# A change to a kernel

A Trainium2 kernel in Tile for eight cores. Each change is traced through the code before it is run; then its result is given, and at the end why.

## The inputs

From the reference program:

~~~python
kernel_name = 'mk_adj_preln_d2_adj_r2_2fbaab'
_drawn_inputs = setup_float32
def setup_float32(seed: int=0):
    np.random.seed(seed)
    _w = jnp.asarray
    def _rec_inputs():
        import jax
        import jax.numpy as jnp
        _gk = jax.random.key(0)
        x = -0.0005207 + 1.001 * jax.random.normal(jax.random.fold_in(_gk, 1), (4096, 128), jnp.float32)
        _a = jax.random.bernoulli(jax.random.fold_in(_gk, 2), 0.00390625, (4096, 4096))
        _a = jnp.logical_or(_a, jnp.swapaxes(_a, -1, -2))
        _a = jnp.logical_or(_a, jnp.eye(4096, dtype=bool))
        _af = _a.astype(jnp.float32)
        _af = _af * jax.random.uniform(jax.random.fold_in(_gk, 3), (4096, 4096), jnp.float32, 0.05, 5.41998)
        adj = _af
        return (x, adj)
    x, adj = _rec_inputs()
    def _L0_gnn_setup():
        import jax, jax.numpy as jnp
        import numpy as np
        N = 4096
        C = 128
        key = jax.random.key(0)
        k1, k2, k3 = jax.random.split(key, 3)
        x = jax.random.normal(k1, (N, C), dtype=jnp.float32)
        evals = jax.random.uniform(k2, (N,), dtype=jnp.float32)
        evecs = jax.random.normal(k3, (N, N), dtype=jnp.float32)
        t = jnp.ones((1,), dtype=jnp.float32)
        return {'x': x, 'evals': evals, 'evecs': evecs, 't': t}
    _L0_gnn_all = _L0_gnn_setup()
    _L0_gnn_in = {k: v for k, v in _L0_gnn_all.items() if k in ('evals', 't')}
    del _L0_gnn_all
    def _L1_gnn_setup():
        import jax, jax.numpy as jnp
        import numpy as np
        N = 4096
        D = 128
        CUTOFF = 1.0
        MU = 1.0
        SIGMA = 0.5
        def sensitivity(r, mu, sigma):
            return jnp.exp(-(1.0 / r - 1.0 / mu) ** 2 / (2.0 * sigma * sigma))
        key = jax.random.key(0)
        k_z, k_d, k_w = jax.random.split(key, 3)
        z = jax.random.normal(k_z, (N, D), dtype=jnp.float32)
        dist_matrix = jax.random.uniform(k_d, (N, N), dtype=jnp.float32) * 2.0 + 0.05
        W = jax.random.normal(k_w, (D, D), dtype=jnp.float32)
        B = jnp.zeros((D,), dtype=jnp.float32)
        return {'z': z, 'dist_matrix': dist_matrix, 'W': W, 'B': B}
    _L1_gnn_all = _L1_gnn_setup()
    _L1_gnn_in = {k: v for k, v in _L1_gnn_all.items() if k in ('W', 'B')}
    del _L1_gnn_all
    return {'x': x, 'adj': adj, 'L0_gnn_evals': _L0_gnn_in['evals'], 'L0_gnn_t': _L0_gnn_in['t'], 'L1_gnn_W': _L1_gnn_in['W'], 'L1_gnn_B': _L1_gnn_in['B']}
def setup_float32(seed=0):
    import zlib
    import numpy as np
    out = dict(_drawn_inputs(seed))
    spreads = {'L1_gnn_B': (0.0, 0.8)}
    factors = {'L1_gnn_W': 8.0}
    for name, (base, spread) in spreads.items():
        noise = np.random.default_rng([zlib.crc32(name.encode()), seed]).standard_normal(out[name].shape)
        drawn = base * np.exp(spread * noise) if base else spread * noise
        out[name] = jnp.asarray(drawn.astype(out[name].dtype))
    for name, factor in factors.items():
        out[name] = (out[name] * factor).astype(out[name].dtype)
    return out
def setup_inputs():
    return {k: jnp.asarray(v).astype(jnp.bfloat16) for k, v in setup_float32(0).items()}
~~~

## The kernel

This version passes the check below.

~~~python
import math
import concourse.bass as bass
from concourse import mybir
from concourse.masks import make_identity
AF = mybir.ActivationFunctionType
ALU = mybir.AluOpType
bf = mybir.dt.bfloat16
f16 = mybir.dt.float16
f32 = mybir.dt.float32
i16 = mybir.dt.int16
CH = ("core_a", "core_b", "hbm")
GROUPS = [list(range(8))]
SQ2 = math.sqrt(2.0)
ACT_EVAC = (1, 3, 5)
def input_shard_spec():
    return {"x": (CH, None), "adj": (CH, None)}
def kernel(tc, ins, outs):
    nc = tc.nc
    x, adj, ev, t, W, B = (ins[k] for k in ("x", "adj", "L0_gnn_evals", "L0_gnn_t", "L1_gnn_W", "L1_gnn_B"))
    out = outs[0]
    with tc.sbuf_pool(name="sb", bufs=1) as sb, tc.psum_pool(name="ps", bufs=1) as ps, tc.manual_schedule():
        rcv = [sb.tile([128, 8, 128], bf, name=f"rcv{i}") for i in range(4)]
        yall = [sb.tile([128, 8, 128], bf, name=f"yall{i}") for i in range(4)]
        mall = [sb.tile([128, 8, 128], bf, name=f"mall{b}") for b in range(4)]
        G = [sb.tile([128, 8, 256], bf, name=f"G{i}") for i in range(2)]
        shared = [a[:] for a in rcv + yall + mall + G]
        av = adj.rearrange("(p j) (g k) -> g p j k", j=4, g=8)
        A = [sb.tile([128, 4, 512], bf, name=f"A{g}") for g in range(8)]
        E = sb.tile([8, 512], bf, name="E")
        nc.scalar.dma_start(out=E[:], in_=ev.rearrange("(g m) -> g m", g=8))
        tb = sb.tile([128, 1], bf, name="tb")
        nc.scalar.dma_start(out=tb[:], in_=t.rearrange("(o n) -> o n", o=1).to_broadcast([128, 1]))
        nc.sync.dma_start(out=A[0][:, 0:2], in_=av[0][:, 0:2])
        xs = sb.tile([128, 4, 128], bf, name="xs")
        nc.sync.dma_start(out=xs[:], in_=x.rearrange("(p j) c -> p j c", p=128))
        nc.sync.dma_start(out=A[0][:, 2:4], in_=av[0][:, 2:4])
        for g in range(1, 4):
            nc.sync.dma_start(out=A[g][:], in_=av[g])
        Ws = sb.tile([128, 128], bf, name="Ws")
        nc.sync.dma_start(out=Ws[:], in_=W[:, :])
        Bs = sb.tile([1, 128], bf, name="Bs")
        nc.sync.dma_start(out=Bs[:], in_=B.rearrange("(o n) -> o n", o=1))
        for g in range(4, 8):
            nc.sync.dma_start(out=A[g][:], in_=av[g])
        ident = sb.tile([128, 128], bf, name="ident")
        make_identity(nc, ident[:])
        ones = sb.tile([1, 128], bf, name="ones")
        nc.vector.memset(ones[:], 1.0)
        mhalf = sb.tile([128, 4], f32, name="mhalf")
        nc.vector.memset(mhalf[:], -0.5)
        m2 = sb.tile([128, 1], f32, name="m2")
        nc.vector.memset(m2[:], -SQ2)
        nln2 = sb.tile([128, 1], f32, name="nln2")
        nc.vector.memset(nln2[:], -math.log(2.0))
        nc.scalar.preload_act_table_set("exp_and_others")
        warm = ps.tile([128, 512], f32, name="warm", tag="acc3", bufs=1)
        def keep_warm(n):
            for i in range(n):
                nc.tensor.matmul(warm[:, 0:128], lhsT=ident[:], rhs=ident[:], start=True, stop=True)
        keep_warm(19)
        mv1 = sb.tile([128, 4, 2], f32, name="mv1")
        st1 = sb.tile([128, 4, 6], f32, name="st1")
        for j in range(4):
            nc.vector.bn_stats(st1[:, j], xs[:, j])
        for j in range(4):
            nc.vector.bn_aggr(mv1[:, j], st1[:, j])
        negt = sb.tile([128, 1], f32, name="negt")
        nc.vector.tensor_scalar(negt[:], tb[:], 1e-8, -1.0, op0=ALU.max, op1=ALU.mult)
        ep = ps.tile([128, 4, 8], bf, name="ep", tag="s1", bufs=2)
        for b in range(4):
            nc.tensor.transpose(ep[:, b], E[:].rearrange("g (i b) -> g b i", b=4)[:, b], ident[0:8, 0:8])
        coef = sb.tile([128, 4, 8], f32, name="coef")
        nc.scalar.activation(coef[:], ep[:], AF.Exp, scale=negt[:], bias=nln2[:])
        ve1 = sb.tile([128, 4], f32, name="ve1")
        nc.vector.tensor_scalar(ve1[:], mv1[:, :, 1], 1e-5, None, op0=ALU.add)
        rs1 = sb.tile([128, 4], f32, name="rs1")
        nc.gpsimd.tensor_tensor(rs1[:], ve1[:], mhalf[:], op=ALU.pow)
        h = sb.tile([128, 4, 128], bf, name="h")
        tmp1 = sb.tile([128, 2, 128], f32, name="tmp1")
        nmr = sb.tile([128, 4], f32, name="nmr")
        def norm1():
            nc.vector.scalar_tensor_tensor(nmr[:], mv1[:, :, 0], -1.0, rs1[:], op0=ALU.mult, op1=ALU.mult)
            for j in range(2, 4):
                nc.scalar.activation(h[:, j], xs[:, j], AF.Relu, scale=rs1[:, j : j + 1], bias=nmr[:, j : j + 1])
            for j in range(2):
                nc.vector.tensor_scalar(tmp1[:, j], xs[:, j], mv1[:, j, 0:1], rs1[:, j : j + 1], op0=ALU.subtract, op1=ALU.mult)
            nc.vector.tensor_scalar(h[:, 0:2], tmp1[:], 0.0, None, op0=ALU.max)
        AT = [sb.tile([128, 4, 4, 128], bf, name=f"AT{g}") for g in range(8)]
        Wt = [sb.tile([128, 2, 8, 2, 128], bf, name=f"Wt{gp}") for gp in range(4)]
        q = [sb.tile([128, 8, 4, 128], f16, name=f"q{gp}") for gp in range(4)]
        S1 = [sb.tile([128, 8, 128], bf, name=f"S1{i}") for i in range(4)]
        def blk(g, j, b):
            return A[g][:, j].rearrange("p (i b) -> p b i", b=4)[:, b]
        def masked(g):
            return Wt[g // 2][:, g % 2].rearrange("p a b c -> p (a b c)")
        def transposes(g):
            for half in range(2):
                nb, nj = (4, 2) if g == 0 else (2, 4)
                b0, j0 = (0, 2 * half) if g == 0 else (2 * half, 0)
                tp = ps.tile([128, nb, nj, 128], bf, name="tp", tag="tp", bufs=2)
                for b in range(nb):
                    for j in range(nj):
                        nc.tensor.transpose(tp[:, b, j], blk(g, j0 + j, b0 + b), ident[:])
                nc.vector.tensor_scalar(AT[g][:, b0 : b0 + nb, j0 : j0 + nj], tp[:], 2.0, None, op0=ALU.mult)
                if g == 0:
                    keep_warm(6)
        def weights1(g):
            nc.vector.tensor_scalar(masked(g).bitcast(i16), AT[g][:].rearrange("p a b c -> p (a b c)").bitcast(i16), 16383, None, op0=ALU.bitwise_and)
            nc.scalar.activation(q[g // 2][:, 4 * (g % 2) : 4 * (g % 2) + 4].rearrange("p a b c -> p (a b c)"), masked(g), AF.Abs_reciprocal_sqrt, scale=0.5, bias=2e-5)
        def square(g, jh, eng):
            v = q[g // 2][:, 4 * (g % 2) : 4 * (g % 2) + 4, 2 * jh : 2 * jh + 2].rearrange("p a b c -> p a (b c)")
            eng.tensor_tensor(v, v, v, op=ALU.mult)
        def stage1(g):
            s1 = ps.tile([128, 4, 128], f32, name="s1", tag="s1", bufs=2)
            for b in range(4):
                for j in range(4):
                    nc.tensor.matmul(s1[:, b], lhsT=blk(g, j, b), rhs=h[:, j], start=(j == 0), stop=(j == 3))
            dst = S1[g // 2][:, 4 * (g % 2) : 4 * (g % 2) + 4]
            if g in ACT_EVAC:
                for b in range(4):
                    nc.scalar.mul(dst[:, b], s1[:, b], coef[:, b, g : g + 1])
            else:
                nc.vector.tensor_tensor(dst, s1[:], coef[:, :, g].unsqueeze(2).to_broadcast([128, 4, 128]), op=ALU.mult)
        acc = [ps.tile([128, 128], f32, name=f"acc{j}", tag=f"acc{j}", bufs=1) for j in range(4)]
        yown = [sb.tile([128, 128], bf, name=f"yown{i}") for i in range(4)]
        Bb = sb.tile([128, 128], f32, name="Bb")
        x1 = sb.tile([128, 4, 128], f32, name="x1")
        with tc.collective(replica_groups=GROUPS, shared_outs=shared, sems=14) as cc:
            sem = iter(cc.sems)
            def scatter(i):
                s = next(sem)
                n = cc.remote_dma_broadcast_einops(rcv[i][:], S1[i][:], remote_sem=s, rearrange="R p S f -> S p R f")
                cc.wait_inc(s, n, acquire=[rcv[i][:]])
            def gather(dst, src):
                s = next(sem)
                n = cc.remote_dma_broadcast_einops(dst[:], src, remote_sem=s, repeat="R p f -> S p R f")
                cc.wait_inc(s, n, acquire=[dst[:]])
            def reduce(i):
                red = ps.tile([128, 128], f32, name="red", tag="s1", bufs=2)
                for s in range(8):
                    nc.tensor.matmul(red[:], lhsT=ident[:], rhs=rcv[i][:, s], start=(s == 0), stop=(s == 7))
                nc.vector.tensor_copy(yown[i][:], red[:])
                gather(yall[i], yown[i][:])
            def stage2(i, j):
                for idx in range(8):
                    nc.tensor.matmul(acc[j][:], lhsT=AT[2 * i + idx // 4][:, idx % 4, j], rhs=yall[i][:, idx], start=False, stop=(i == 3 and idx == 7))
            def soft(jh, gp):
                nc.scalar.activation(Wt[gp][:, jh], q[gp][:, :, 2 * jh : 2 * jh + 2], AF.Derivative_Erf, scale=SQ2, bias=m2[:])
            st2 = sb.tile([128, 4, 6], f32, name="st2")
            mv2 = sb.tile([128, 4, 2], f32, name="mv2")
            ve2 = sb.tile([128, 4], f32, name="ve2")
            rs2 = sb.tile([128, 4], f32, name="rs2")
            hr = sb.tile([128, 4, 128], bf, name="hr")
            hT = sb.tile([128, 4, 128], bf, name="hT")
            msg = sb.tile([128, 4, 128], bf, name="msg")
            hp, mp = {}, {}
            def ln_a(j):
                nc.vector.bn_stats(st2[:, j], acc[j][:])
            def ln_b(j):
                nc.vector.bn_aggr(mv2[:, j], st2[:, j])
            def ln_c(j):
                nc.vector.tensor_scalar(hr[:, j], acc[j][:], mv2[:, j, 0:1], 0.0, op0=ALU.subtract, op1=ALU.max)
                nc.vector.tensor_scalar(ve2[:, j : j + 1], mv2[:, j, 1:2], 1e-5, 4 / math.pi, op0=ALU.add, op1=ALU.mult)
                nc.gpsimd.tensor_tensor(rs2[:, j : j + 1], ve2[:, j : j + 1], mhalf[:, 0:1], op=ALU.pow)
            def ln_d(j):
                hp[j] = ps.tile([128, 128], bf, name="hp", tag="tp", bufs=2)
                nc.tensor.transpose(hp[j][:], hr[:, j], ident[:])
            def ln_e(j):
                nc.vector.tensor_copy(hT[:, j], hp[j][:])
            def ln_f(j):
                mp[j] = ps.tile([128, 128], f32, name="mp", tag="s1", bufs=2)
                nc.tensor.matmul(mp[j][:], lhsT=hT[:, j], rhs=Ws[:], start=True, stop=True)
            def ln_g(j):
                nc.vector.scalar_tensor_tensor(msg[:, j], mp[j][:], rs2[:, j : j + 1], Bb[:], op0=ALU.mult, op1=ALU.add)
                gather(mall[j], msg[:, j])
                nc.vector.tensor_copy(x1[:, j], acc[j][:])
            V, P = nc.vector, nc.gpsimd
            transposes(0)
            norm1()
            weights1(0)
            transposes(1)
            stage1(0)
            weights1(1)
            square(0, 0, P)
            transposes(2)
            weights1(2)
            for j in range(4):
                nc.tensor.matmul(acc[j][:], lhsT=ident[:], rhs=xs[:, j], start=True, stop=False)
            for g in range(3, 8):
                transposes(g)
                stage1(g - 2)
                if g == 4:
                    scatter(0)
                if g == 6:
                    scatter(1)
                weights1(g)
                square(g - 2, 0, P)
                if g == 6:
                    reduce(0)
            stage1(6)
            stage1(7)
            scatter(2)
            scatter(3)
            reduce(1)
            bp = ps.tile([128, 128], f32, name="bp", tag="s1", bufs=2)
            nc.tensor.matmul(bp[:], lhsT=ones[:], rhs=Bs[:], start=True, stop=True)
            for j in range(4):
                stage2(0, j)
            square(6, 0, V)
            reduce(2)
            square(7, 0, V)
            nc.vector.tensor_scalar(Bb[:], bp[:], math.sqrt(math.pi) / 2, None, op0=ALU.mult)
            stage2(1, 0)
            stage2(1, 1)
            reduce(3)
            stage2(1, 2)
            stage2(1, 3)
            for g in range(4):
                square(g, 1, V)
            for jh in range(2):
                for gp in range(4):
                    soft(jh, gp)
            stage2(2, 0)
            stage2(2, 1)
            stage2(3, 0)
            ln_a(0)
            stage2(3, 1)
            ln_b(0)
            ln_a(1)
            ln_c(0)
            stage2(2, 2)
            ln_d(0)
            ln_b(1)
            ln_e(0)
            ln_c(1)
            stage2(3, 2)
            ln_f(0)
            ln_a(2)
            ln_d(1)
            ln_g(0)
            ln_b(2)
            ln_e(1)
            ln_c(2)
            stage2(2, 3)
            ln_f(1)
            stage2(3, 3)
            ln_d(2)
            ln_g(1)
            ln_a(3)
            ln_e(2)
            ln_b(3)
            ln_f(2)
            ln_c(3)
            ln_g(2)
            ln_d(3)
            ln_e(3)
            ln_f(3)
            ln_g(3)
            for g in range(4, 8):
                square(g, 1, V)
            acc3 = [ps.tile([128, 128], f32, name=f"acc3{j}", tag=f"acc{j}", bufs=1) for j in range(4)]
            def w3(g, b, j):
                return Wt[g // 2][:, j // 2, 4 * (g % 2) + b, j % 2]
            for jh in range(2):
                if jh == 0:
                    order = [(g, b) for b in range(4) for g in range(8)]
                else:
                    order = [(g, b) for g in range(8) for b in range(4)]
                for i, (g, b) in enumerate(order):
                    for j in (2 * jh, 2 * jh + 1):
                        nc.tensor.matmul(acc3[j][:], lhsT=w3(g, b, j), rhs=mall[b][:, g], start=(i == 0), stop=(i == 31))
                res = sb.tile([128, 2, 128], bf, name=f"res{jh}")
                for e in range(2):
                    nc.vector.tensor_tensor(res[:, e], acc3[2 * jh + e][:], x1[:, 2 * jh + e], op=ALU.add)
                gather(G[jh], res[:].rearrange("p j c -> p (j c)"))
                nc.sync.dma_start(out=out.rearrange("(r p j) c -> p r j c", p=128, j=4)[:, :, 2 * jh : 2 * jh + 2], in_=G[jh][:].rearrange("p r (j c) -> p r j c", j=2))
~~~

## The check

Each version is built for the chip and then run in the instruction-level simulator with its race detector on. The run must end, and the outputs must be finite and agree with the reference within bounds. A version can fail by a data race, a semaphore race, a deadlock, NaN or inf, wrong values, a read of memory that it has not written, or a refusal by the build. The simulator fills memory that was never written with NaN and refuses most reads of bytes that still belong to an earlier tile. Tile gives a tile its slot at its first write; tiles of one tag take their slots in the order in which the code first writes them, while other ready work may be reordered; a deadlock over slots is found when the kernel is built.

## Change 1, to the kernel above

~~~diff
--- before.py
+++ after.py
@@ -2,6 +2,8 @@
 import concourse.bass as bass
 from concourse import mybir
 from concourse.masks import make_identity
+from concourse.libnrt import CoreAddress
+from concourse.replica_groups import get_dma_mask_from_physical, logical_to_physical_core_id
 AF = mybir.ActivationFunctionType
 ALU = mybir.AluOpType
 bf = mybir.dt.bfloat16
@@ -71,6 +73,7 @@
             nc.tensor.transpose(ep[:, b], E[:].rearrange("g (i b) -> g b i", b=4)[:, b], ident[0:8, 0:8])
         coef = sb.tile([128, 4, 8], f32, name="coef")
         nc.scalar.activation(coef[:], ep[:], AF.Exp, scale=negt[:], bias=nln2[:])
+        nc.scalar.preload_act_table_set("abs_reciprocal_sqrt_and_small")
         ve1 = sb.tile([128, 4], f32, name="ve1")
         nc.vector.tensor_scalar(ve1[:], mv1[:, :, 1], 1e-5, None, op0=ALU.add)
         rs1 = sb.tile([128, 4], f32, name="rs1")
@@ -135,6 +138,16 @@
                 s = next(sem)
                 n = cc.remote_dma_broadcast_einops(dst[:], src, remote_sem=s, repeat="R p f -> S p R f")
                 cc.wait_inc(s, n, acquire=[dst[:]])
+            def to_rank0(dst, src):
+                s = next(sem)
+                for arm in tc.SwitchCoreId([mybir.EngineType.Pool]):
+                    rank = arm.logical % 8
+                    phys = [logical_to_physical_core_id(arm.logical - rank + r, arm.node_id_4) for r in range(8)]
+                    root = CoreAddress.from_physical(phys[0])
+                    mask = [get_dma_mask_from_physical(p, phys[0]) for p in phys]
+                    cc.remote_dma(dst[:, rank], src, remote_sem=s, pid=root.pnc, routing_id=root.rid, dma_engine_mask=mask[rank])
+                    if rank == 0:
+                        cc.wait_inc(s, sum(bin(m).count("1") for m in mask), acquire=[dst[:]])
             def reduce(i):
                 red = ps.tile([128, 128], f32, name="red", tag="s1", bufs=2)
                 for s in range(8):
@@ -272,5 +285,5 @@
                 res = sb.tile([128, 2, 128], bf, name=f"res{jh}")
                 for e in range(2):
                     nc.vector.tensor_tensor(res[:, e], acc3[2 * jh + e][:], x1[:, 2 * jh + e], op=ALU.add)
-                gather(G[jh], res[:].rearrange("p j c -> p (j c)"))
+                to_rank0(G[jh], res[:].rearrange("p j c -> p (j c)"))
                 nc.sync.dma_start(out=out.rearrange("(r p j) c -> p r j c", p=128, j=4)[:, :, 2 * jh : 2 * jh + 2], in_=G[jh][:].rearrange("p r (j c) -> p r j c", j=2))
~~~

### Trace

1. The diff, hunk by hunk.
 - Imports: `CoreAddress`, `get_dma_mask_from_physical` and `logical_to_physical_core_id`. No buffer is touched.
 - After the `coef` Exp: `nc.scalar.preload_act_table_set("abs_reciprocal_sqrt_and_small")` on ScalarE. No tile is touched.
 - New helper `to_rank0(dst, src)`: one semaphore from `cc.sems`, a `SwitchCoreId` on Pool, one `cc.remote_dma` into `dst[:, rank]`, and a `wait_inc` under `if rank == 0`.
 - Tail loop: `gather(G[jh], ...)` becomes `to_rank0(G[jh], ...)`. It touches `G[0]` and `G[1]`, each [128, 8, 256] bf16. The output DMA on `nc.sync` is unchanged context.

2. The table preload. Its ScalarE neighbours are the Exp that writes `coef` before it and, in `norm1`, two Relu activations after it. Could Relu or the Exp meet a wrong table? The Exp is issued earlier in the same strict FIFO. The Trainium skill's page on activation LUTs says cheap functions such as relu and copy are in every set, and that a compiler pass puts a load before any activation that needs one. `Abs_reciprocal_sqrt` in `weights1` is what the named set is for. `Derivative_Erf` comes later and needs whichever set holds it, as before. Whether the set name exists is not settled by the printed lines; its form matches `exp_and_others`. No value changes here.

3. Semaphore supply. `sems=14`. The takers are `scatter(0..3)` with 4, `reduce(0..3)` through `gather(yall[i])` with 4, `ln_g(0..3)` through `gather(mall[j])` with 4, and the tail with 2 calls of `to_rank0`. That is 14. `next(sem)` stands outside the switch, so one semaphore is taken per call and not one per arm. The supply is exact, and both tail calls have a semaphore of their own.

4. Destination indices and shapes. `src` is `res[:].rearrange("p j c -> p (j c)")`, [128, 256] bf16, 512 bytes per partition. `dst[:, rank]` is [128, 256].
 - Rank 0 writes `G[jh][:, 0]`, bytes 0 to 511 of each partition.
 - Rank 3 writes `G[jh][:, 3]`, bytes 1536 to 2047.
 - Rank 7 writes `G[jh][:, 7]`, bytes 3584 to 4095.
 The eight slices tile the 4096 bytes without overlap, so on the root no two senders race. The layout equals the "R p f -> S p R f" one of `gather`: source rank along dim 1. The output view `(r p j) c -> p r j c` reads it that way.

5. Address arithmetic. For `arm.logical` = 5, `rank` is 5, and `phys` covers logical 0..7. `phys[0]` is the root for every arm, and `root.pnc` with `root.rid` address it. For logical 0, `rank` is 0 and the base is again 0. Every arm therefore aims at the same core, and arm 0 sends to itself.

6. The count on the root. Does `wait_inc` expect what the senders post? Arm r posts through `mask[r]`, and the root waits for `sum(bin(m).count("1") for m in mask)`, the sum of set bits over all eight masks, its own included. If each engine in a mask posts one increment, the wait passes only when all eight transfers have landed. The Trainium skill describes a semaphore that counts finished engines, each engine's increment landing after its data; the exact posting of `remote_dma` is not printed. The sum is built from the same masks that are passed, so the two sides agree by construction. A wait for the full sum also cannot be met by a part of the senders.

7. The root's output read. `acquire=[dst[:]]` on rank 0's Pool wait is what hands `G[jh]` to the `nc.sync.dma_start` that reads `in_=G[jh][:]`. On rank 0 all 8 slices are filled before that read. Nothing in this closes the matter for the other ranks.

8. The same read on ranks 1 to 7. Who writes their `G`? Every mention of `G` is:
 - the tile line, `G = [sb.tile([128, 8, 256], bf, ...)]`;
 - the list `shared`;
 - the `to_rank0` calls;
 - the output DMA.
 There is no memset and no local copy. In `to_rank0` each arm's only write goes to `phys[0]`. On rank 4, for instance, the arm runs `cc.remote_dma(dst[:, 4], ..., pid=root.pnc, ...)`: the bytes land in rank 0's SBUF, and rank 4's own `G[0][:, 4]` stays untouched. So on ranks 1 to 7 all 4096 bytes per partition of both `G` tiles are never written in the run.

9. Is the output DMA restricted to the root? The line `nc.sync.dma_start(out=out.rearrange(...)..., in_=G[jh][:]...)` stands in the `for jh in range(2)` body, outside the switch and under no `if rank == 0`. All eight cores issue it for `jh` = 0 and 1. Before the change this was right, because `gather` filled `G` on every core and each core wrote a complete `out`. After it, seven cores copy 128 x 8 x 256 unwritten elements per half into `out`. The check's memory is NaN where never written, so the copies carry NaN.

10. Could that be harmless? It could if only rank 0's `out` were compared and a copied NaN passed unnoticed. The printed lines show an `input_shard_spec` and nothing that makes `out` belong to one core. Which cores' outputs are compared is left out. The stated requirement is that outputs are finite.

11. Deadlock. Ranks 1 to 7 send and have no `wait_inc` in their arm; rank 0 waits for eight sends, none of which depends on that wait. No cycle forms. The source `res{jh}` has a separate tile for each half, so half 1 does not overwrite half 0 in flight.

12. Weighing. The table hint, semaphore supply, slices, addresses and root wait hold up. The one fault is met on every schedule: cores 1 to 7 copy never-written `G` to `out`. It can be named an unwritten read, but by the filling rule it shows itself as NaN in those outputs. A pass remains possible if only the root's output is looked at. The forecast is NaN in the output of the non-root cores.

Verdict before the run: it produces NaN or inf (chance of passing: 35 in 100).

### Result

The version read memory that it had not written, or went out of bounds.

~~~text
concourse.bass_interp.WorkerFailure: Worker process crashed during simulation: 2 (exit code 1), 3 (exit code 1), 4 (exit code 1), 5 (exit code 1), 7 (exit code 1), 8 (exit code 1)
Worker 2 raised RuntimeError: Attempt to read data for sbuf tensor G0_114 (id: 18) accessed memory that's uninitialized
(The other workers' errors are in this exception's `raised`, and on stderr.)
~~~

## Trying a fix

Steps 8 and 9 found this: worker 2's uninitialized sbuf tensor `G0_114` is `G[0]`, which only the root receives but every core's output DMA reads. The repair tried here confines that DMA to rank 0, behind its wait; filling peers' `G` would only store placeholders.

~~~diff
--- before.py
+++ after.py
@@ -139,5 +139,5 @@
                 n = cc.remote_dma_broadcast_einops(dst[:], src, remote_sem=s, repeat="R p f -> S p R f")
                 cc.wait_inc(s, n, acquire=[dst[:]])
-            def to_rank0(dst, src):
+            def to_rank0(dst, src, dram):
                 s = next(sem)
                 for arm in tc.SwitchCoreId([mybir.EngineType.Pool]):
@@ -149,4 +149,5 @@
                     if rank == 0:
                         cc.wait_inc(s, sum(bin(m).count("1") for m in mask), acquire=[dst[:]])
+                        nc.gpsimd.dma_start(out=dram, in_=dst[:].rearrange("p r (j c) -> p r j c", j=2))
             def reduce(i):
                 red = ps.tile([128, 128], f32, name="red", tag="s1", bufs=2)
@@ -286,4 +287,3 @@
                 for e in range(2):
                     nc.vector.tensor_tensor(res[:, e], acc3[2 * jh + e][:], x1[:, 2 * jh + e], op=ALU.add)
-                to_rank0(G[jh], res[:].rearrange("p j c -> p (j c)"))
-                nc.sync.dma_start(out=out.rearrange("(r p j) c -> p r j c", p=128, j=4)[:, :, 2 * jh : 2 * jh + 2], in_=G[jh][:].rearrange("p r (j c) -> p r j c", j=2))
+                to_rank0(G[jh], res[:].rearrange("p j c -> p (j c)"), out.rearrange("(r p j) c -> p r j c", p=128, j=4)[:, :, 2 * jh : 2 * jh + 2])
~~~

The DMA now stands in rank 0's arm after its `wait_inc`, so it waits for all eight slices, and no other core reads `G`. It issues from Pool because the switch names Pool alone. Peers send without waiting for the root's output DMA, so Pool's wait closes no cycle. The risks are a comparison that wants `out` from every core, and a mask sum that differs from the increments posted. Passing is more likely than not. Chance of passing: 72 in 100.

The patched version passed the check.

The run confirms that reading `G` on rank 0 alone clears the refusal; it was not run on a chip. The patch cures the fault and keeps the send to one root. The other seven cores now write nothing to `out`; change 1 had already given up their full result. What the try calls "Pool's wait" is the wait of the output DMA that Pool issues: the `wait_inc` itself executes nothing.

## Why change 1 failed

The rule that decides is the check's: most reads of bytes never written, this `dma_start`'s read of its source among them, are refused, on whichever core they are made. Before the change, `gather` pushed every slice to every receiver, so each core had a full buffer to copy. By the code, nothing on rank 0 depends on the seven stray copies, so on a chip the failing version would likely give the root the same result and the other cores' outputs stale bytes (not run).

The trace in hindsight. The cause was right, in steps 8 and 9, but the form foretold was not: NaN in outputs was forecast, and the run stopped at the read.

False: step 12, "by the filling rule it shows itself as NaN in those outputs", and step 9, "the copies carry NaN": the simulator refused the read, so no such copy was made. Step 12's "A pass remains possible if only the root's output is looked at" is false too, and so is step 10's "It could if only rank 0's `out` were compared and a copied NaN passed unnoticed": the check fails a version for the unwritten read itself, whichever outputs are compared. Step 7, "rank 0's Pool wait": `cc.wait_inc` by default executes nothing; rank 0's later read of `G[jh]` waits for the count.

Step 6 rested on a guess about how `remote_dma` posts increments. Step 10's doubt, whether non-root outputs are compared, is likely settled by the patched version: it passed although its non-root cores write nothing to `out`.

To carry over. When a gather to all cores becomes a send to one root, check each later read of the destination that all cores still issue: on non-root cores that buffer must have another writer, or the read must be confined to the root.
